# A change to a kernel

A Trainium2 kernel in raw Bass. Each change is traced through the code before it is run; then its result is given, and at the end why.

## The kernel

This version passes the check below. Parts that the changes do not touch are left out, as marked.

~~~python
from contextlib import ExitStack
import numpy as np
import concourse.bass as bass
from concourse import mybir
F32 = mybir.dt.float32
BF16 = mybir.dt.bfloat16
I32 = mybir.dt.int32
ALU = mybir.AluOpType
ACT = mybir.ActivationFunctionType
AX_X = mybir.AxisListType.X
DVE_ENGINE = mybir.EngineType.DVE
PE_ENGINE = mybir.EngineType.PE
# ... lines 13 to 26 left out
GROUPS = -(-TILES // P)
E_PAD = GROUPS * P * P
G = 8
RING = 4
# ... lines 31 to 62 left out
    at, end = {}, 0
    for name, w in widths:
        at[name] = (end, end + w)
# ... lines 66 to 98 left out
def each(turn, eng, count, body, peeled=0):
    for b in range(peeled):
        body(b, b % turn, True)
    with eng.Fori(peeled // turn, (count - 1) // turn) as i:
        for u in range(turn):
            body(turn * i + u, u, True)
    for b in range((count - 1) // turn * turn, count):
        body(b, b % turn, b < count - 1)
def each_pair(eng, count, body, peeled=0):
    each(2, eng, count, body, peeled)
def build(nc, inp, out):
    top = ExitStack()
    with top:
# ... lines 112 to 130 left out
        banks = top.enter_context(nc.psum_tensor("banks", [P, 8, 512], F32))
# ... lines 132 to 175 left out
        at, at_end = columns(("first_key", STEPS), ("last_key", 1 + STEPS), ("own_key", 2 * BATCHES), ("near", 2 * BATCHES * G))
# ... lines 177 to 205 left out
        with st:
# ... lines 207 to 209 left out
            before = sb(st, "before", [P, GROUPS, NB + 1])
# ... lines 211 to 235 left out
            with nc.Block() as blk:
# ... lines 237 to 239 left out
                def _(dve):
# ... lines 241 to 258 left out
                    step(v.tensor_tensor(before[:, :, :], block_i[:, :].unsqueeze(2).broadcast_to([P, GROUPS, NB + 1]),
                                         block_of.unsqueeze(1).broadcast_to([P, GROUPS, NB + 1]), ALU.is_lt), "before")
# ... lines 261 to 320 left out
                    step(last, "rows")
# ... lines 322 to 370 left out
                def _(pe):
# ... lines 372 to 377 left out
                    pe.wait_ge(idx_dve, at["before"])
                    for g in range(GROUPS):
                        last = nc.tensor.matmul(banks[:, 0, 0:NB + 1], ones[:, :], before[:, g, :], start=(g == 0), stop=(g == GROUPS - 1))
# ... lines 381 to 399 left out
                    pe.wait_ge(idx_dve, at["rows"])
# ... lines 401 to 423 left out
        def first_node_stage():
            st = ExitStack()
            with st:
# ... lines 427 to 432 left out
                wgt, turn = (sb(st, f"n0_{name}", [P, GROUPS, P]) for name in ("wgt", "turn"))
# ... lines 434 to 438 left out
                with nc.Block() as blk:
# ... lines 440 to 463 left out
                    def _(act):
# ... lines 465 to 472 left out
                        for b in range(NB):
                            if b == EARLY - 2:
                                coef_roots(act, EARLY, NB, COEF_STEPS)
                            if b == 40:
                                act.wait_ge(cut_steps, 4)
                                nc.scalar.activation(wgt[:, :, :], turn[:, :, :], ACT.Sin, scale=float(np.pi)).then_inc(sine_done, 1)
# ... lines 479 to 484 left out
                    def _(pe):
# ... lines 486 to 488 left out
                        def turn(b):
# ... lines 490 to 495 left out
                        turn(0)
                        for b in range(NB):
                            u = b % 2
                            if b + 1 < NB:
                                turn(b + 1)
# ... lines 501 to 508 left out
                    def _(dve):
# ... lines 510 to 547 left out
                        def turns_of_edges():
                            dve.wait_ge(wgt_in, 16)
                            v.tensor_scalar(turn[:, :, :], wgt[:, :, :], 0.5 / CUTOFF, None, ALU.mult).then_inc(cut_steps, 1)
                            dve.wait_ge(cut_steps, 1)
                            v.tensor_scalar(wgt[:, :, :], turn[:, :, :], ROUNDER, None, ALU.add).then_inc(cut_steps, 1)
# ... lines 553 to 555 left out
                        def parts_of_turns():
                            dve.wait_ge(cut_steps, 3)
                            v.tensor_tensor(turn[:, :, :], turn[:, :, :], wgt[:, :, :], ALU.subtract).then_inc(cut_steps, 1)
                        def sine_squares():
                            dve.wait_ge(sine_done, 1)
                            v.tensor_tensor(turn[:, :, :], wgt[:, :, :], wgt[:, :, :], ALU.mult).then_inc(cut_steps, 1)
                        def cutoffs():
                            dve.wait_ge(cut_steps, 5)
                            v.tensor_scalar(cut[:, :, :], turn[:, :, :], -1.0, 1.0, ALU.mult, ALU.add).then_inc(cut_steps, 1)
# ... lines 565 to 604 left out
                                parts_of_turns()
                            if b == 41:
                                sine_squares()
                            if b == 42:
                                cutoffs()
                            if b == 43:
                                cutoff_part(0)
                            if b == 44:
                                cutoff_rest(0)
                            if b == 45:
                                cutoff_part(1)
                            if b == 46:
                                cutoff_rest(1)
                            if b == 47:
                                cutoff_part(2)
        def gather_batches(pool, table, width, rows, gathered, summed_tile, picks_read=None, tile_by_tile=False):
            def gather(n, u):
                if picks_read and n == RING - 2:
                    pool.wait_ge(picks_read, 1)
                for q in range(G):
                    if not is_step(n, q):
                        continue
                    pool.wait_ge(summed_tile, summed(n - RING, q))
                    at = src_idx[:, n * G + q:n * G + q + 1]
                    nc.gpsimd.indirect_dma_start(out=rows[:, u, q, 0:width], out_offset=None, in_=table,
                                                 in_offset=bass.IndirectOffsetOnAxis(ap=at, axis=0)).then_inc(gathered[u * G + q if tile_by_tile else u], 16)
            turns(gather)
            for u in range(RING):
                if not tile_by_tile:
                    pool.wait_ge(gathered[u], arrived(BATCHES - RING + u, u))
                for q in range(G if tile_by_tile else 0):
                    pool.wait_ge(gathered[u * G + q], tile_arrived(BATCHES - RING + u, q))
        def arrived(n, u):
            before = range(u, n + 1, RING)
            return 16 * sum(is_step(m, q) for m in before for q in range(G))
        def tile_arrived(n, q):
            return 16 * sum(is_step(m, q) for m in range(n % RING, n + 1, RING))
        def load_blocks(engine, n):
            return nc.values_load_multi_w_load_instructions(
                batch_row[0:1, bass.ds(n, 1), 0:G].squeeze(1), engines=[engine], min_val=0, max_val=NB - 1,
                skip_runtime_bounds_check_because="clamped when they were made")[1]
        class RowAhead:
            def __init__(self, count):
                self.count = count
                self.read(0)
            def read(self, n):
                if not inside(n):
                    return
                self.blocks = nc.values_load_multi_w_load_instructions(
                    batch_row[0:1, bass.ds(n, 1), 0:self.count].squeeze(1), engines=[DVE_ENGINE], min_val=0, max_val=NB - 1,
                    skip_runtime_bounds_check_because="clamped when they were made")[1]
        def load_ranked(engine, k):
            return nc.values_load_multi_w_load_instructions(
                ranked[0:1, bass.ds(k, 1)], engines=[engine], min_val=0, max_val=NB - 1,
                skip_runtime_bounds_check_because="a block's number")[1][0]
        def load_short(engine, k):
            return nc.values_load_multi_w_load_instructions(
                ranked_full[0:1, bass.ds(k, 1)], engines=[engine], min_val=0, max_val=NB - 2,
                skip_runtime_bounds_check_because="clamped when they were made")[1][0]
        def of_node(ap, b):
            return ap[:, bass.ds(b, 1), :].squeeze(1)
        def summed(j, q):
            return (j + RING) * G + q + 1
# ... lines 668 to 675 stand in the diff
        def add_tile(dve, j, q, block, summed_tile, added, width, turn=4):
            if not is_step(j, q):
                return
# ... lines 679 to 685 stand in the diff
            GH = G * heads
            ring_w = max(row_w, sum_w)
            st = ExitStack()
            with st:
                rows = edge_rows if many else sb(st, f"{tag}_rows", [P, RING, G, ring_w])
                hot = sb(st, f"{tag}_hot", [P, RING, G, P])
                apart = sb(st, f"{tag}_apart", [P, G, P], BF16)
                restart = sb(st, f"{tag}_restart", [GH, 2, FLAGS], BF16)
                maxes = sb(st, f"{tag}_maxes", [GH, P])
                tops = sb(st, f"{tag}_tops", [GH, NEIGHBOURS])
                carry = sb(st, f"{tag}_carry", [GH, 2])
                val = sb(st, f"{tag}_val", [P, GH])
                sums = sb(st, f"{tag}_sums", [P, 3, GH])
                leaky = sb(st, f"{tag}_leaky", [P, RING, 3, GH])
                power = sb(st, f"{tag}_power", [P, 2, GH])
                scale_to = sb(st, f"{tag}_scale_to", [P, heads])
                ends = sb(st, f"{tag}_ends", [P, RING, 2, heads])
                if many:
                    hotT = sb(st, f"{tag}_hotT", [P, G, P], BF16)
                    score_parts = sb(st, f"{tag}_score_parts", [P, NB, PART_W], BF16)
                    node_rows_in = sb(st, f"{tag}_node_rows", [P, 2, G, P], BF16)
                    apartT = sb(st, f"{tag}_apartT", [P, G, P], BF16)
                    at_dst = sb(st, f"{tag}_at_dst", [P, GH])
                else:
                    weight = sb(st, f"{tag}_weight", [P, RING, G])
                    weighted_hot = sb(st, f"{tag}_weighted_hot", [P, 2, G, P])
                node = node_work(st) if node_work else None
                gathered = [sem(f"{tag}_gathered{u}") for u in range(RING)]
                restart_in = [sem(f"{tag}_restart_in{u}") for u in range(2)]
                (apart_ready, hot_ready, val_ready, val_turned, scan_fwd, scan_ready, max_turned, leaky_ready, power_ready, ends_ready, exp_ready,
                 tops_ready, tops_spread, carry_ready, scan_on_ready, weighted, delta_ready, scale_ready, scaled, summed_tile, added, logit_ready) = (sem(f"{tag}_{n}") for n in (
                     "apart_ready", "hot_ready", "val_ready", "val_turned", "scan_fwd", "scan_ready", "max_turned", "leaky_ready",
                     "power_ready", "ends_ready", "exp_ready", "tops_ready", "tops_spread", "carry_ready", "scan_on_ready", "weighted", "delta_ready", "scale_ready", "scaled", "summed_tile", "added", "logit_ready"))
                if many:
                    apartT_ready, hotT_ready, dst_scores, sums_ready, own_ready = (sem(f"{tag}_{n}") for n in (
                        "apartT_ready", "hotT_ready", "dst_scores", "sums_ready", "own_ready"))
                    split_steps, parts_ready = sem(f"{tag}_split_steps"), sem(f"{tag}_parts_ready")
                    cutoff_picked, cutoff_kept = sem(f"{tag}_cutoff_picked"), sem(f"{tag}_cutoff_kept")
                    node_rows_ready = [sem(f"{tag}_node_rows_in{u}") for u in range(2)]
                scan_psum = banks[0:GH, 0, 0:P]
                spread_psum = banks[:, 0, P:P + NEIGHBOURS]
                carry_psum = spread_psum[0:GH, :]
                max_psum = banks[:, 0, MAX_AT:MAX_AT + GH]
                leads = ident[0:GH, :] if many else const_("lead")[0:G * HEADS, :]
                same_head = const_("same_head")[0:GH, :] if many else ones[0:GH, :]
                of_last = const_(f"of_tile{heads}")[0:GH, G - 1:G]
                top_of_tile = const_(f"tops{heads}")[0:GH, :].rearrange("p (d c) -> p d c", d=2)
                with nc.Block() as blk:
                    @blk.gpsimd
                    def _(pool):
                        gather_batches(pool, table, row_w, rows, gathered, summed_tile, cutoff_picked if many else None)
                    @blk.sync
                    def _(sp):
                        def load(n, u):
                            sp.wait_ge(scan_ready, free(n))
                            sp.sem_inc(carriers, 1)
                            flags = restart_line[bass.ds(n * G, G), :].unsqueeze(1).broadcast_to([G, heads, FLAGS])
                            sp.dma_start(restart[:, u, :], flags).then_inc(restart_in[u], 16)
                        def load_rows(n, u):
                            sp.wait_ge(apartT_ready, free(n))
                            sp.sem_inc(carriers, 1)
                            sp.dma_start(node_rows_in[:, u, :, :].rearrange("p q e -> p (q e)"),
                                         node_line[bass.ds(n * SLOTS, SLOTS)].partition_broadcast(P)).then_inc(node_rows_ready[u], 16)
# ... lines 749 to 774 left out
                    def _(act):
                        if many:
                            act.sem_inc(apartT_ready, 2)
                        def one_hot(n, u):
# ... lines 779 to 784 left out
                            nc.scalar.activation(hot[:, u, :, :], apart[:, :, :], ACT.Relu, bias=ones[:, 0:1], scale=-1.0).then_inc(hot_ready, 1)
# ... lines 786 to 798 left out
                        def exponent(n, u):
                            act.wait_ge(power_ready, n + 1)
                            if many:
                                to = rows[:, u, :, D:D + 2 * HEADS].rearrange("p t (c h) -> p c t h", c=2)
# ... lines 803 to 806 left out
                            else:
# ... lines 808 to 810 left out
                                act.wait_ge(summed_tile, summed(n - 2, G - 1))
                                for q in range(G):
                                    nc.scalar.activation(weighted_hot[:, u % 2, q, :], hot[:, u, q, :], ACT.Copy, scale=weight[:, u, q:q + 1]).then_inc(weighted, 1)
# ... lines 814 to 869 left out
                    def _(pe):
                        pe.sem_inc(summed_tile, RING * G)
                        def dst_side(n, blocks, first, end):
# ... lines 873 to 879 left out
                            for q in range(first, end):
                                last = nc.tensor.matmul(banks[:, 7, q * PART_W:(q + 1) * PART_W], hotT[:, q, :],
                                                        score_parts[:, bass.ds(blocks[q], 1), :].squeeze(1), start=True, stop=True)
# ... lines 883 to 896 left out
                        def delta(n, u):
# ... lines 898 to 901 left out
                            before, first = hot[:, (u - 1) % RING, G - 1, :], hot[:, u, 0, :]
                            nc.tensor.matmul(banks[:, 6, 0:heads], before, ends[:, u, 1, :], start=True, stop=False)
                            nc.tensor.matmul(banks[:, 6, 0:heads], first, ends[:, u, 0, :], start=False, stop=True).then_inc(delta_ready, 1)
                        def sums_of(j, u, q):
                            if many:
                                if q % (G // 2) == 0:
                                    pe.wait_ge(weighted, 2 * j + q // (G // 2) + 1)
                                by = hot[:, u, q, :]
# ... lines 910 to 912 left out
                            sum_tile(pe, j, q, by, rows[:, u, q, 0:sum_w], summed_tile, added, sum_w)
# ... lines 914 to 931 left out
                        def batch(j, r, k=None, last=None):
                            u, un = r, (r + 1) % RING
                            more, still = inside(j + 1), inside(j + 2)
                            blocks = load_blocks(PE_ENGINE, j + 2) if many and still else None
# ... lines 936 to 942 left out
                            if many and still:
                                dst_side(j + 2, blocks, 0, 3)
# ... lines 945 to 950 left out
                            if many and still:
                                dst_side(j + 2, blocks, 3, G)
# ... lines 953 to 971 left out
                    def _(dve):
                        v = nc.vector
                        dve.sem_inc(scan_ready, 2)
                        dve.sem_inc(added, 4)
                        v.memset(tops[:, :], 0.0).then_inc(tops_ready, 1)
                        v.memset(leaky[:, :, :, :], 0.0)
                        v.memset(hot[:, RING - 1, :, :], 0.0)
                        if many:
                            v.memset(rows[:, 0:RING - 2, :, ACC_W - 1:ACC_W], 1.0)
# ... lines 981 to 996 left out
                        def value(n, u):
                            dve.wait_ge(gathered[u], arrived(n, u))
                            if many:
                                dve.wait_ge(logit_ready, n + 1)
                                v.tensor_tensor(val[:, :].rearrange("p (t h) -> p t h", t=G), rows[:, u, :, D:ROW0],
                                                at_dst[:, :].rearrange("p (t h) -> p t h", t=G), ALU.max).then_inc(val_ready, 1)
                            else:
                                v.tensor_tensor(sums[:, 0, :].unsqueeze(2), rows[:, u, :, D + 1:D + 2], edge_q[:, bass.ds(n * G, G)].unsqueeze(2), ALU.add).then_inc(logit_ready, 1)
# ... lines 1005 to 1031 left out
                        def logit(n, u):
                            dve.wait_ge(logit_ready, n + 1)
                            v.tensor_tensor(sums[:, 0, :].rearrange("p (t h) -> p t h", t=G), rows[:, u, :, D:ROW0],
# ... lines 1035 to 1056 left out
                        def weigh(n, u, half):
                            dve.wait_ge(exp_ready, n + 1)
                            to = rows[:, u, half * G // 2:(half + 1) * G // 2, 0:D].rearrange("p t (h c) -> p t h c", h=HEADS)
                            e = banks[:, 1, half * GH // 2:(half + 1) * GH // 2].rearrange("p (t h) -> p t h", t=G // 2)
                            v.tensor_tensor(to, to, e.unsqueeze(3).broadcast_to([P, G // 2, HEADS, HEAD_DIM]), ALU.mult).then_inc(weighted, 1)
                        def rescale(j, block):
                            dve.wait_ge(scale_ready, j + 1)
                            dve.wait_ge(added, j * G + 4)
# ... lines 1065 to 1082 left out
                        if many:
# ... lines 1084 to 1086 left out
                            v.memset(rows[:, RING - 2:RING, :, ACC_W - 1:ACC_W], 1.0)
# ... lines 1088 to 1104 left out
                        def batch(j, r, k=None, last=None):
                            u, un = r, (r + 1) % RING
                            more, still = inside(j + 1), inside(j + 2)
                            blocks = ahead.blocks
                            even = r % 2 == 0
                            if not many:
                                b, b_last = blocks[G], blocks[G + 1]
                            def add(q):
                                add_tile(dve, j, q, blocks[q], summed_tile, added, sum_w)
                            rescale(j, blocks[0])
# ... lines 1115 to 1123 left out
                            if k is not None and even:
                                node.dve_share(dve, k, b, added, j)
# ... lines 1126 to 1141 left out
                            if k is not None and not even:
                                node.dve_guess(dve, k)
                            add(4)
                            if still:
                                value(j + 2, (r + 2) % RING)
                            if last is not None and not even:
                                node.dve_row(dve, last, b_last)
                            add(5)
                            if k is not None and not even:
                                node.dve_refine(dve, k, 0)
                            if many and more:
                                weigh(j + 1, un, 0)
                            add(6)
                            if many and more:
                                weigh(j + 1, un, 1)
                            ahead.read(j + 1)
                            if k is not None and not even:
                                node.dve_refine(dve, k, 1)
                            add(7)
                            if still:
                                tile_maxima(j + 2, r % 2)
                        ahead = RowAhead(G if many else ROW_REGS)
                        if many:
                            turns(batch)
                        else:
                            node.dve_start(dve)
                            node_turns(batch)
                        if not many:
                            k, end = IN_LOOP - 1, NB - 1
                            b, b_end = load_ranked(DVE_ENGINE, k), load_ranked(DVE_ENGINE, end)
                            node.dve_share(dve, end, b_end, added, BATCHES)
                            node.dve_refine(dve, k, 2)
                            node.dve_coefs(dve, k)
                            node.dve_add(dve, end, b_end)
                            node.dve_stats(dve, end, b_end)
                            node.dve_aggregate(dve, end)
                            node.dve_guess(dve, end)
                            node.dve_refine(dve, end, 0)
                            node.dve_refine(dve, end, 1)
                            node.dve_row(dve, k, b)
                            node.dve_refine(dve, end, 2)
                            node.dve_coefs(dve, end)
                            node.dve_row(dve, end, b_end)
        def plain_edges(tag, table, width, filtered, node_work):
            st = ExitStack()
            with st:
                rows = sb(st, f"{tag}_rows", [P, RING, G, width])
                hot = sb(st, f"{tag}_hot", [P, 2, G, P])
                if filtered:
                    scaled = sb(st, f"{tag}_scaled", [P, 2, G, RADIAL + 1])
                    edge_in = sb(st, f"{tag}_edge_in", [P, RING, G, EDGE_DIM + RADIAL])
                    scaledT = sb(st, f"{tag}_scaledT", [3 * (RADIAL + 1), 2, 3, P])
                    wr = sb(st, f"{tag}_wr", [3 * (RADIAL + 1), 3 * FILTERS])
                    we = sb(st, f"{tag}_we", [P, 2 * EDGE_DIM])
                    attn = sb(st, f"{tag}_attn", [P, 2, P])
                    be_attn = sb(st, f"{tag}_be_attn", [P, 1])
                    logit_part = sb(st, f"{tag}_logit_part", [P, G, EDGE_DIM])
                gathered = [sem(f"{tag}_gathered{u}") for u in range(RING if filtered else RING * G)]
                hot_ready, summed_tile, added, columns_ready = (sem(f"{tag}_{n}") for n in ("hot_ready", "summed_tile", "added", "columns_ready"))
                if filtered:
                    edge_ready = [sem(f"{tag}_edge_in{u}") for u in range(RING)]
                    (scaled_ready, turned, scaledT_ready, filters, filtered_rows, logits, products, w_in, attn_ready,
                     we_attn_psum, we_attn_ready) = (sem(f"{tag}_{n}") for n in (
# ... lines 1205 to 1211 stand in the diff
                with nc.Block() as blk:
                    @blk.gpsimd
                    def _(pool):
                        gather_batches(pool, table, width, rows, gathered, summed_tile, tile_by_tile=not filtered)
                    if not filtered:
                        @blk.sync
                        def _(sp):
                            each_pair(sp, NB, lambda k, u, _: node.sp_store(sp, k))
                            node.sp_end(sp)
                    if filtered:
                        @blk.sync
                        def _(sp):
                            node.sp_start(sp)
                            for to, name in ((wr, "w_r2m"), (we, "we")):
                                sp.dma_start(to[:, :], inp[name]).then_inc(w_in, 16)
                            def load(n, u):
                                tiles = nc.values_load_multi_w_load_instructions(
                                    step_tile[:, bass.ds(n * G, G)], engines=[SP_ENGINE], min_val=0, max_val=TILES - 1,
                                    skip_runtime_bounds_check_because="clamped when they were made")[1]
                                sp.wait_ge(scaled_ready, n + 1)
                                sp.sem_inc(carriers, 1)
                                sp.wait_ge(logits, n + 1)
                                sp.sem_inc(carriers, 1)
                                for q in range(G):
                                    if not is_step(n, q):
                                        continue
                                    sp.dma_start(edge_in[:, u, q, :], inp["edge_attr"][bass.ds(tiles[q] * P, P), :]).then_inc(edge_ready[u], 16)
                            turns(load)
                            for u in range(RING):
                                sp.wait_ge(edge_ready[u], arrived(BATCHES - RING + u, u))
                    @blk.scalar
                    def _(act):
                        if filtered:
                            act.sem_inc(scaledT_ready, 1)
                        def keep_scaledT(n, w):
                            act.wait_ge(turned, n + 1)
                            act.wait_ge(filters, free(n))
                            nc.scalar.copy(scaledT[:, w, :, :], banks[0:3 * (RADIAL + 1), 6, 0:3 * P].rearrange("p (g e) -> p g e", g=3)).then_inc(scaledT_ready, 1)
                        def scale_radial(n, u, w):
                            act.wait_ge(edge_ready[u], arrived(n, u))
                            if later(n, 1):
                                act.wait_ge(turned, n - 1)
                            act.sem_inc(carriers, 1)
                            nc.scalar.copy(scaled[:, w, :, RADIAL:].squeeze(2), cutoff[:, bass.ds(n * G, G)])
                            for q in range(G):
                                last = nc.scalar.activation(scaled[:, w, q, 0:RADIAL], edge_in[:, u, q, EDGE_DIM:], ACT.Copy, scale=cutoff[:, bass.ds(n * G + q, 1)])
                            last.then_inc(scaled_ready, 1)
                        if filtered:
                            act.sem_inc(scaled_ready, RING)
                        if filtered:
                            scale_radial(0, 0, 0)
                            scale_radial(1, 1, 1)
                            keep_scaledT(0, 0)
                            keep_scaledT(1, 1)
                        def batch(j, r, k=None, last=None):
                            if filtered and inside(j + 2):
                                scale_radial(j + 2, (r + 2) % RING, r % 2)
                            if filtered and r % 2 == 0:
                                if k is not None:
                                    node.act_take(act, k, load_ranked(ACT_ENGINE, k), added, j)
                                if last is not None:
                                    node.act_store(act, last)
                                if k is not None:
                                    node.act_keep_sums(act, k)
                                    node.act_bias(act, k)
                            elif filtered and k is not None:
                                node.act_root(act, k)
                                node.act_norm(act, k, load_ranked(ACT_ENGINE, k))
                                node.act_keep(act, k)
                            if filtered and inside(j + 2):
                                keep_scaledT(j + 2, r % 2)
                        if filtered:
                            node.act_start(act)
                            node_turns(batch)
                            node.act_store(act, IN_LOOP - 1)
                            for k in range(IN_LOOP, NB):
                                b = load_ranked(ACT_ENGINE, k)
                                node.act_take(act, k, b, added, BATCHES)
                                node.act_keep_sums(act, k)
                                node.act_bias(act, k)
                                node.act_root(act, k)
                                node.act_norm(act, k, b)
                                node.act_keep(act, k)
                                node.act_store(act, k)
                            node.act_end(act)
                    @blk.tensor
                    def _(pe):
                        pe.sem_inc(summed_tile, RING * G)
                        if filtered:
                            pe.sem_inc(filters, 2)
                            pe.wait_ge(w_in, 32)
                            pe.wait_ge(attn_ready, 1)
                            for c0, c1, rhs in ((0, EDGE_DIM, lambda k: we[:, k * EDGE_DIM:(k + 1) * EDGE_DIM]), (EDGE_DIM, EDGE_DIM + 1, lambda k: col("be", k))):
                                for k in range(2):
                                    last = nc.tensor.matmul(banks[:, 2, c0:c1], attn[:, k, :], rhs(k), start=(k == 0), stop=(k == 1))
                            last.then_inc(we_attn_psum, 1)
                            pe.wait_ge(we_attn_ready, 1)
                        def turn_scaled(n, w):
                            pe.wait_ge(scaled_ready, n + RING + 1)
                            pe.wait_ge(scaledT_ready, n + 1)
                            for g, q in enumerate((0, 3, 5)):
                                last = nc.tensor.transpose(banks[0:3 * (RADIAL + 1), 6, g * P:(g + 1) * P],
                                                           scaled[:, w, q:q + 3, :].rearrange("p q c -> p (q c)"), ident)
                            last.then_inc(turned, 1)
                        def make_filters(n, w):
                            pe.wait_ge(scaledT_ready, n + 2)
                            if later(n):
                                pe.wait_ge(filtered_rows, n)
                            for bank, q0, q1, at in by_bank:
                                g, c = min(q0 // 3, 2), (q0 - (0, 3, 5)[min(q0 // 3, 2)])
                                last = nc.tensor.matmul(banks[:, bank, at * P:(at + q1 - q0) * P], scaledT[:, w, g, :],
                                                        wr[:, c * FILTERS:(c + q1 - q0) * FILTERS], start=True, stop=True)
                            last.then_inc(filters, 1)
                        def sums_of(j, u, q):
                            if not is_step(j, q):
                                return
                            if q == 0:
                                if filtered:
                                    pe.wait_ge(filtered_rows, j + 1)
# ... lines 1331 to 1337 stand in the diff
                            make_filters(0, 0)
                        def batch(j, u, k=None, last=None):
                            even = filtered and u % 2 == 0
                            odd = filtered and k is not None and u % 2 == 1
                            sums_of(j, u, 0)
                            if even and last is not None:
                                node.pe_product(pe, last)
                            if odd:
                                node.pe_to_node(pe, k)
                            for q in range(1, 4):
                                sums_of(j, u, q)
                            if filtered and inside(j + 1):
                                make_filters(j + 1, (u + 1) % 2)
                            sums_of(j, u, 4)
                            if even and k is not None:
                                node.pe_turn_sums(pe, k)
                            sums_of(j, u, 5)
                            sums_of(j, u, 6)
                            if even and k is not None:
                                node.pe_lin(pe, k)
                            sums_of(j, u, 7)
                            if odd:
                                node.pe_turn(pe, k)
                            if filtered and inside(j + 2):
                                turn_scaled(j + 2, u % 2)
                        if not filtered:
                            turns(batch)
                        else:
                            node.pe_start(pe)
                            node_turns(batch)
                            node.pe_product(pe, IN_LOOP - 1)
                            for k in range(IN_LOOP, NB):
                                node.pe_turn_sums(pe, k)
                                node.pe_lin(pe, k)
                                node.pe_to_node(pe, k)
                                node.pe_turn(pe, k)
                                node.pe_product(pe, k)
                    @blk.vector
                    def _(dve):
                        v = nc.vector
                        dve.sem_inc(added, 4)
                        v.tensor_copy(columns, iota_n).then_inc(columns_ready, 1)
                        dve.wait_ge(columns_ready, 1)
                        if filtered:
                            dve.sem_inc(logits, RING)
                            for k in range(2):
                                last = v.tensor_scalar(attn[:, k, :], ones[:, :], col("attn", k), None, ALU.mult)
                            last.then_inc(attn_ready, 1)
                            dve.wait_ge(we_attn_psum, 1)
                            v.tensor_copy(we_attn, banks[:, 2, 0:EDGE_DIM])
                            v.tensor_copy(be_attn[:, :], banks[:, 2, EDGE_DIM:EDGE_DIM + 1]).then_inc(we_attn_ready, 1)
                            dve.wait_ge(we_attn_ready, 1)
                        def one_hot(n, u):
                            where = dst_loc[:, bass.ds(n * G, G)]
                            v.tensor_tensor(hot[:, u % 2, :, :], columns.unsqueeze(1).broadcast_to([P, G, P]),
                                            where.unsqueeze(2).broadcast_to([P, G, P]), ALU.is_equal).then_inc(hot_ready, 1)
                        def filter_rows(n, u, part):
                            if part == 0:
                                dve.wait_ge(gathered[u], arrived(n, u))
                                dve.wait_ge(filters, ready(n))
                            for bank, q0, q1, at in by_bank[2 * part:2 * part + 2]:
                                to = rows[:, u, q0:q1, :]
                                last = v.tensor_tensor(to, to, banks[:, bank, at * P:(at + q1 - q0) * P].rearrange("p (q f) -> p q f", q=q1 - q0), ALU.mult)
                            if part == 1:
                                last.then_inc(filtered_rows, 1)
                        def logit_products(n, u):
                            dve.wait_ge(edge_ready[u], arrived(n, u))
                            dve.wait_ge(logits, n + RING)
                            v.tensor_tensor(logit_part[:, :, :], edge_in[:, u, :, 0:EDGE_DIM], we_attn.unsqueeze(1).broadcast_to([P, G, EDGE_DIM]), ALU.mult).then_inc(products, 1)
                        def edge_logits(n):
                            dve.wait_ge(products, n + 1)
                            v.tensor_reduce(edge_q[:, bass.ds(n * G, G)], logit_part[:, :, :], AX_X, ALU.add).then_inc(logits, 1)
                        node.dve_start(dve)
                        one_hot(0, 0)
                        if filtered:
                            for n in range(2):
                                logit_products(n, n)
                                edge_logits(n)
                            for part in range(2):
                                filter_rows(0, 0, part)
                        def batch(j, u, k=None, last=None):
                            un, u2 = (u + 1) % RING, (u + 2) % RING
                            blocks = ahead.blocks
# ... lines 1421 to 1427 stand in the diff
                            if filtered and inside(j + 2):
                                edge_logits(j + 2)
                            if first and not filtered:
                                node.dve_scale(dve, k, b, added, j)
                            add(1)
                            if filtered and second:
                                node.dve_add(dve, k, b)
                            if inside(j + 1):
                                one_hot(j + 1, un)
                            ahead.read(j + 1)
                            add(2)
                            if filtered and second:
                                node.dve_stats(dve, k, b)
                            if filtered and last is not None and u % 2 == 0:
                                node.dve_row(dve, last)
                            if filtered and inside(j + 1):
                                filter_rows(j + 1, un, 0)
                            add(3)
                            if filtered and second:
                                node.dve_aggregate(dve, k)
                            if filtered and inside(j + 1):
                                filter_rows(j + 1, un, 1)
                            if first and not filtered:
                                node.dve_add(dve, k, b)
                            add(4)
                            add(5)
                            if filtered and second:
                                node.dve_coefs(dve, k)
                            add(6)
                            add(7)
                        ahead = RowAhead(ROW_REGS)
                        node_turns(batch)
                        if filtered:
                            node.dve_row(dve, IN_LOOP - 1)
                            for k in range(IN_LOOP, NB):
                                b = load_ranked(DVE_ENGINE, k)
                                node.dve_add(dve, k, b)
                                node.dve_stats(dve, k, b)
                                node.dve_aggregate(dve, k)
                                node.dve_coefs(dve, k)
                                node.dve_row(dve, k)
                        else:
                            for k in range(IN_LOOP, NB):
                                b = load_ranked(DVE_ENGINE, k)
                                node.dve_scale(dve, k, b, added, BATCHES)
                                node.dve_add(dve, k, b)
                        if filtered:
                            dve.wait_ge(logits, BATCHES + RING)
                            v.tensor_scalar(edge_q[:, 0:BATCHES * G], edge_q[:, 0:BATCHES * G], be_attn[:, 0:1], None, ALU.add)
        def column_stats(dve, RT, part, i, width, last, done):
            dve.wait_ge(done, ready(i))
            for f in range(2):
                nc.vector.bn_stats(part[:, f, bass.ds(i, 1), :].squeeze(1), RT[:, f, bass.ds(i * width, last if isinstance(i, int) else width)])
        def column_norm(dve, part, count, whole, scaling, gamma, beta, steps, root_ready):
            v = nc.vector
            n = 0
            def link(ins):
                nonlocal n
                n += 1
                ins.then_inc(steps, 1)
                dve.wait_ge(steps, n)
            link(v.memset(scaling[:, :, :], 0.0))
            for f in range(2):
# ... lines 1491 to 1501 left out
        def layer0_tail():
            st = ExitStack()
            with st:
# ... lines 1505 to 1508 left out
                weights = [sb(st, name, [P, width]) for name, width in (("wo", 2 * D), ("w1", 2 * FF), ("w2", 4 * D))]
# ... lines 1510 to 1514 left out
        def attention_out(RT, part, whole, scaling, weights, weights_in):
            st = ExitStack()
            with st:
# ... lines 1518 to 1532 left out
                with nc.Block() as blk:
# ... lines 1534 to 1567 left out
                    def _(pe):
# ... lines 1569 to 1571 left out
                        def turn(b, u):
# ... lines 1573 to 1577 left out
                        def block(b, u, more):
                            if more:
                                turn(b + 1, 1 - u)
# ... lines 1581 to 1589 left out
                        turn(0, 0)
# ... lines 1591 to 1706 left out
        def add_and_filter(RT, scaling, w, w_in):
            st = ExitStack()
            with st:
# ... lines 1710 to 1722 left out
                with nc.Block() as blk:
# ... lines 1724 to 1765 left out
                    def _(pe):
                        def turn(b):
# ... lines 1768 to 1793 left out
                        for s in range(NB + SET + 4):
# ... lines 1795 to 1798 left out
                            if s < NB:
                                turn(s)
# ... lines 1801 to 1854 left out
        class GcnNode:
# ... lines 1856 to 1861 left out
            def dve_scale(self, dve, k, b, added, j):
                dve.wait_ge(added, steps_before(j) + 4)
# ... lines 1864 to 1879 left out
        class GatNode:
# ... lines 1881 to 1904 left out
            def dve_share(self, dve, k, b, added, j):
                dve.wait_ge(added, steps_before(j) + 4)
# ... lines 1907 to 1934 left out
            def dve_refine(self, dve, k, turn):
                v, n = nc.vector, self.norm
                root = self.bits[:, 1:2].bitcast(F32) if turn == 0 else n[:, 4:5]
                done = STEPS2 * k + 5 + 3 * turn
# ... lines 1939 to 1943 left out
                v.tensor_tensor(n[:, 6:7] if turn == REFINES - 1 else n[:, 4:5], root, n[:, 5:6], ALU.mult).then_inc(self.steps, 1)
# ... lines 1945 to 1986 left out
        class FilterNode:
# ... lines 1988 to 2032 left out
            def act_take(self, act, k, b, added, j):
                act.wait_ge(added, steps_before(j) + 4)
# ... lines 2035 to 2132 left out
        to, at = (whole, CONST[name]) if name in CONST else (at_first, PREP[name])
# ... lines 2134 to 2156 left out
def kernel(**inputs):
# ... lines 2158 to 2161 left out
    def padded(array, rows, value=0):
        fill = np.full((rows - array.shape[0],) + array.shape[1:], value, array.dtype)
# ... lines 2164 to 2206 left out
~~~

## The check

Each version is built for the chip and then run in the instruction-level simulator with its race detector on. The run must end, and the outputs must be finite and agree with the reference within bounds. A version can fail by a data race, a semaphore race, a deadlock, NaN or inf, wrong values, a read of memory that it has not written, or a refusal by the build. The simulator fills memory that was never written with NaN and refuses most reads of bytes that still belong to an earlier tile. The race detector takes semaphore waits and drains, with what follows from them, as order. Queue order serves between TensorE's matmuls and transposes, except in the row-tile case below; on another engine it does not order a compute instruction's write after an earlier compute instruction's read, whatever the distance. It also counts as data races, when nothing orders them, two engines on one PSUM bank and 32-partition quadrant, reads included; two matmuls from different row tiles of one tiling mode into one bank and quadrant; and two Pool instructions in which different Q7 cores both read or both write the same 16 partitions, the cores being counted from each operand's start partition. A wait on an engine's compute instruction covers its earlier compute instructions. Most reads of SBUF or PSUM bytes last written under another tensor's name are refused, padding included.

## Change 1, to the kernel above

~~~diff
--- before.py
+++ after.py
@@ -668,8 +668,13 @@
         def sum_tile(pe, j, q, onehot, rows, summed_tile, added, width, turn=4):
             if not is_step(j, q):
                 return
-            pe.wait_ge(added, j * G + bank_free(q, turn))
-            nc.tensor.matmul(banks[:, 2 + q % turn, 0:width], onehot, rows, start=True, stop=True).then_inc(summed_tile, 1)
+            pe.wait_ge(added, max(4, j * G + bank_free(q, turn)))
+            nc.tensor.matmul(sum_area(q, width, turn), onehot, rows, start=True, stop=True).then_inc(summed_tile, 1)
+        def sum_area(q, width, turn):
+            if turn < G:
+                return banks[:, 2 + q % turn, 0:width]
+            a_bank = 512 // width
+            return banks[:, 2 + q // a_bank, q % a_bank * width:(q % a_bank + 1) * width]
         def bank_free(q, turn):
             before = q - turn if q >= turn else max(e for e in range(G) if e % turn == q) - G
             return before + 5
@@ -679,7 +684,7 @@
             dve.wait_ge(summed_tile, summed(j, q))
             dve.wait_ge(added, j * G + q + 4)
             at = acc[:, bass.ds(block, 1), 0:width].squeeze(1)
-            nc.vector.tensor_tensor(at, at, banks[:, 2 + q % turn, 0:width], ALU.add).then_inc(added, 1)
+            nc.vector.tensor_tensor(at, at, sum_area(q, width, turn), ALU.add).then_inc(added, 1)
         def softmax_edges(tag, table, row_w, sum_w, heads, node_work=None):
             many = heads > 1
             slope = ATT0_SLOPE if many else ATT2_SLOPE
@@ -1205,7 +1210,7 @@
                          "scaled_ready", "turned", "scaledT_ready", "filters", "filtered_rows", "logits", "products", "w_in",
                          "attn_ready", "we_attn_psum", "we_attn_ready"))
                     by_bank = ((0, 0, 3, 0), (1, 3, 6, 0), (0, 6, 7, 3), (1, 7, 8, 3))
-                sum_banks = 3 if filtered else 4
+                sum_turn = G
                 columns = banks[:, 5, 0:P] if filtered else banks[:, 6, 0:P]
                 we_attn = banks[:, 5, P:P + EDGE_DIM]
                 node = node_work(st, logit_part) if filtered else node_work(st)
@@ -1331,7 +1336,7 @@
                                 pe.wait_ge(hot_ready, j + 1)
                             if not filtered:
                                 pe.wait_ge(gathered[u * G + q], tile_arrived(j, q))
-                            sum_tile(pe, j, q, hot[:, u % 2, q, :], rows[:, u, q, :], summed_tile, added, width, sum_banks)
+                            sum_tile(pe, j, q, hot[:, u % 2, q, :], rows[:, u, q, :], summed_tile, added, width, sum_turn)
                         if filtered:
                             turn_scaled(0, 0)
                             turn_scaled(1, 1)
@@ -1421,7 +1426,7 @@
                             first, second = k is not None and u % 2 == 0, k is not None and u % 2 == 1
                             b = blocks[G]
                             def add(q):
-                                add_tile(dve, j, q, blocks[q], summed_tile, added, width, sum_banks)
+                                add_tile(dve, j, q, blocks[q], summed_tile, added, width, sum_turn)
                             if filtered and inside(j + 2):
                                 logit_products(j + 2, u2)
                             add(0)
~~~

### Trace

1. The diff, in order.
 - `sum_tile`: the wait on `added` becomes `max(4, j * G + bank_free(q, turn))`. The matmul output becomes `sum_area(q, width, turn)`.
 - `sum_area` is new. For `turn < G` it gives the old bank `2 + q % turn`. Otherwise it packs `512 // width` tiles to a bank, starting at bank 2.
 - `add_tile`: its PSUM input becomes `sum_area(...)`. Its waits on `summed_tile` and `added` stay.
 - `plain_edges`: `sum_banks` (3 filtered, 4 otherwise) becomes `sum_turn = G`, which is 8.
 - The two callers, PE `sums_of` and DVE `add`, pass `sum_turn`.

2. Does the softmax stage change? It calls with the default `turn=4`, and 4 < 8, so `sum_area` returns `banks[:, 2 + q % 4, 0:width]` as before. `bank_free(0, 4)` takes e in {0, 4}, so before = 4 - 8 = -4 and the result is 1. For j=0, q=0 the wait was 1 and is now 4. DVE starts with `dve.sem_inc(added, 4)`, a single increment that waits for nothing, so 4 is reached. For q=3, before = 7 - 8 = -1 and the result is 4, unchanged. For q=4 it is 0 + 5 = 5, also unchanged. For j=1, q=0 it is 9. No new wait there goes beyond what the DVE supplies, and the softmax stage closes.

3. What is the width in the filtered stage? `filter_rows` multiplies `rows[:, u, q0:q1, :]` by a bank slice of `(q1 - q0) * P` columns, viewed as `(q f)`. The last dimension of `rows` is `width`, so width = P = 128. Then `a_bank` = 512 // 128 = 4.
 - q=0: bank 2, columns 0:128.
 - q=1: bank 2, columns 128:256.
 - q=2: bank 2, columns 256:384.
 - q=3: bank 2, columns 384:512.
 - q=4 to 7: bank 3, the same four column ranges.
 Each output is 512 bytes per partition and stays in one 2 KiB bank. Shapes and bounds are legal, and the tensor name `banks` is unchanged.

4. Do the areas meet the other users of PSUM? In the filtered stage `columns` and `we_attn` lie in bank 5, `scaledT` is turned in bank 6, and filters use banks 0 and 1. The sums now use banks 2 and 3, which were already among the old banks 2, 3 and 4. The one-time use of bank 2 for `we_attn` is read out by the DVE before its `node.dve_start`. PE waits `we_attn_ready` at 1, and the second copy carries that increment. The row `wait_ge(we_attn_ready, 1)` on PE therefore covers both copies. This closes. The banks used by the node parts are left out.

5. Does `start=True` on one tile damage its neighbour? The Trainium skill's PSUM page says `first_mm` clears written bits over the whole bank, not data. Each tile is one matmul with `start=True, stop=True`, and no later matmul accumulates onto it. The values of the neighbours survive, so no wrong sum arises this way.

6. What does the PE wait now guarantee? With turn=8 every q is below turn, and the only e with e % 8 == q is q itself. So before = q - 8 and `bank_free` = q - 3. The wait is `max(4, 8j + q - 3)`.
 - j=0, all q: q - 3 is at most 4, so the wait is 4, met by the initial increment.
 - j=1, q=0: max(4, 5) = 5, so the add of (0,0), which takes `added` from 4 to 5, is done.
 - j=5, q=1: 40 - 2 = 38. The add of (4,1), number 33 from zero, raises `added` from 37 to 38.
 - A full later batch B, q=7: 8B + 4, so the add of (B-1, 7) is done.
 Reuse of the same columns is thus protected, one whole batch back. There is no deadlock either: the DVE add of (j,q) waits `summed(j, q)` = (j + 4) * 8 + q + 1 and `added` at 8j + q + 4, both supplied in order.

7. Is reuse of the same columns enough? PE writes q+1 while the DVE may read q. Take j=0 in the filtered stage.
 - PE issues the matmul of q=1 into bank 2, columns 128:256, after `wait_ge(added, 4)`. It increments `summed_tile`.
 - PE then issues the matmul of q=2 into bank 2, columns 256:384. Its wait on `added` is also 4.
 - In between, PE `batch` has only `for q in range(1, 4): sums_of(j, u, q)`. For q > 0 with `filtered`, `sums_of` adds no wait.
 - The DVE, in `add(1)`, waits `summed_tile >= summed(0, 1)` = 34, which the matmul of q=1 meets. It then reads `banks[:, 2, 128:256]`.
 The suspicion is whether anything orders that DVE read with the matmul of q=2. The matmul would need `added >= 6`, and it has only 4. The DVE read would need `summed_tile >= 35`, and it has only 34. Nothing closes it in either direction.

8. Does the disjointness of columns save it? The PSUM page of the Trainium skill says that TensorE writing and VectorE reading one bank and 32-partition quadrant at once raise `PSUM_COLLISION`, including at disjoint columns of the bank. Both accesses span 128 partitions, so all four quadrants meet. The check also counts any such pair as a data race.

9. How did the old code order it? With turn=3, q=1 used bank 3 and q=2 bank 4, and a return to bank 2 at q=3 waited for before = 0, giving 5, so the add of q=0 was complete. Each bank had a single tile in flight. The new wait covers only the column range, not the bank. The middle trip j=5 has the same gap: the matmul of q=2 waits 39, while the add of (5,1) raises `added` to 46.

10. The unfiltered stage uses the same code. Its width is not printed. If it is at most 256, `a_bank` is at least 2 and q=0 and q=1 share bank 2. There PE waits `gathered[...]` before each tile, which comes from the DMA queue and not from the DVE's add, so it does not order the pair either.

11. One side question: if `turns` runs in `eng.Fori`, `j` is a register expression, and `max(4, ...)` compares it with an integer in Python. The definition of `turns` and the behaviour of such a comparison are left out, so nothing is concluded from it. In integer trips `max` does what step 6 says. If trips in the loop have j of at least 1, the expression itself is already 5 or more.

12. Weighing. Values, shapes, column reuse and progress all hold. The fault is that PE fills the next tile of bank 2 or 3 while the DVE adds the previous tile out of the same bank, with no wait between them in any batch. It is first met in the first batch of a plain stage. The forecast is a data race in the form of a PSUM bank conflict. A build refusal over the `max` on a register expression remains a lesser possibility.

Verdict before the run: it fails with a data race (chance of passing: 5 in 100).

### Result

The version failed with a data race.

~~~text
PsumBankConflict: PSUM bank conflict (core 0): DVE READ(banks) and the earlier PE WRITE(banks) both use PSUM bank 2, partitions 0-31, and nothing orders them: the earlier instruction is PE instruction #3641 and engine DVE is only synchronized with PE instructions through #3638.
Prior Instruction I-51804 :  PE Matmult wait:S[e1_added]>=4 out=[dt.float32@banks_set+1408:[[4096, 128], [1, 128]]] in=[dt.float32@e1_rows_set+384:[[4096, 128], [1, 128]], dt.float32@e1_hot_set+384:[[2048, 128], [1, 128]]] start_tensor_calc=True stop_tensor_calc=True tile_size=(128, 128) tile_position=(0, 0)  update:S[e1_summed_tile]++1
Current Instruction I-55744 : DVE TensorTensor out=[dt.float32@acc_set:R[DVE_tmp_55749][[13377, 128], [1, 128]]] in=[dt.float32@acc_set:R[DVE_tmp_55749][[13377, 128], [1, 128]], dt.float32@banks_set+1024:[[4096, 128], [1, 128]]] op=AluOpType.add  update:S[e1_added]++1
~~~

## Trying a fix

Step 7 found it. The message's pair is one batch-0 case: the DVE add of q=0 reads `banks_set+1024`, while PE instruction #3641, waiting only `e1_added`>=4, writes q=3 at `banks_set+1408`. DVE is synchronized only through #3638. Ownership must pass by bank, both ways.

~~~diff
--- before.py
+++ after.py
@@ -669,5 +669,5 @@
             if not is_step(j, q):
                 return
-            pe.wait_ge(added, max(4, j * G + bank_free(q, turn)))
+            pe.wait_ge(added, max(4, j * G + bank_free(bank_tiles(q, width, turn)[-1], turn)))
             nc.tensor.matmul(sum_area(q, width, turn), onehot, rows, start=True, stop=True).then_inc(summed_tile, 1)
         def sum_area(q, width, turn):
@@ -676,4 +676,8 @@
             a_bank = 512 // width
             return banks[:, 2 + q // a_bank, q % a_bank * width:(q % a_bank + 1) * width]
+        def bank_tiles(q, width, turn):
+            a_bank = 512 // width if turn >= G else 1
+            first = q // a_bank * a_bank
+            return range(first, min(first + a_bank, G))
         def bank_free(q, turn):
             before = q - turn if q >= turn else max(e for e in range(G) if e % turn == q) - G
@@ -682,5 +686,6 @@
             if not is_step(j, q):
                 return
-            dve.wait_ge(summed_tile, summed(j, q))
+            filled = max(e for e in bank_tiles(q, width, turn) if is_step(j, e))
+            dve.wait_ge(summed_tile, summed(j, filled))
             dve.wait_ge(added, j * G + q + 4)
             at = acc[:, bass.ds(block, 1), 0:width].squeeze(1)
~~~

DVE now reads a bank only after its last real tile, and PE refills it only after the previous batch's last add there; the softmax stages keep single-tile waits. At width 128, batch 1 tile 0 waits 8. `is_step` avoids waiting for absent final tiles. The main risk is deadlock: adds 0 to 3 now need the node work before tile 3, adds 4 to 7 that before tile 7. Printed order looks acyclic, but the node waits are left out, as is `max` on loop expressions. Chance of passing: 77 in 100.

The patched version passed the check.

The run bears out the bank hand-over and shows no deadlock from the longer waits; the patched version was not run on a chip. It cures the fault and keeps the packing. It gives up the overlap of adding one tile while others of its bank are filled; at width 128 the other bank stays open to PE. The `is_step` guard and each side's wait were not tested alone. The printed code shows no further place to mend.

## Why change 1 failed

The rule that decides the case is on the Trainium skill's PSUM page: two engines must be kept apart by PSUM bank and 32-partition quadrant, even when their columns are disjoint.

Before the change each tile had a bank to itself while in flight. With `turn` 3, q=3 came back to bank 2 only after a wait for 5, past the add of q=0.

A chip would be exposed too: the page measures error 1004 and wrong reads when such accesses overlap. That they overlap in this kernel was not run.

The trace in hindsight. The forecast of the trace was right. Steps 7 and 8 decided it and hold: no order between the two engines, and a rule that goes by bank. Step 7 worked the write of q=2 against the read of q=1; the message names another pair with the same gap.

Width in `e1` is 128, so step 10's packing condition holds if `e1` is the unfiltered stage, which the print does not tell. Step 11's `max` did not stop the build, and the patched version passed with it still in place.

To carry over. When several PE output tiles are packed into one PSUM bank, check the waits for every pair of a PE write and another engine's read that share the bank and a 32-partition quadrant, not only for pairs on the same columns: one of the two must be ordered after the other. Filling the whole bank before the first read, and reading all of it before the next fill, is one way to do this. Handing the bank over tile by tile is another.
